# A change to a kernel

A Trainium2 kernel in raw Bass. Each change is traced through the code before it is run; then its result is given, and at the end why.

## The inputs

The reference program's inputs, by name, type and shape:

~~~text
x: float32 [64, 64, 1024]
itok_B_78_3631: int32 [64]
itok_B_0_7: int32 [64]
itok_B_2182_4065: int32 [64]
_lenS: int32 [64]
L0_cond_log_dt: float32 [64]
L0_cond_C: float32 [64, 64, 2]
L0_cond_log_A_real: float32 [64, 64]
L0_cond_A_imag: float32 [64, 64]
L0_cond_D: float32 [64]
L1_cond_W_sess: float32 [8, 64, 128]
L1_cond_b_sess: float32 [8, 128]
L1_cond_W2: float32 [128, 64]
L1_cond_b2: float32 [64]
~~~

## The kernel

This version passes the check below. Parts that the changes do not touch are left out, as marked.

~~~python
import math
from contextlib import ExitStack
import concourse.bass as bass
from concourse import mybir
# ... lines 5 to 10 stand in the diff
N = 64
HID, SESS = 128, 8
P = 128
CH = T // P
# ... lines 15 to 28 stand in the diff
    eng.wait_ge(sem, value)
def build_program(nc, x, len1, sid, len2, chans, log_dt, cc, log_a, a_imag, dskip, w_sess, b_sess, w2, b2, out):
    kr = nc.dram_tensor("kr", (C, KPAD), F32, kind="Internal").ap()
    x_rows = x.rearrange("b c t -> (b c) t")
    out_rows = out.rearrange("b c t -> (b c) t")
    toeplitz = bass.AP(kr.tensor, 0, [[KPAD, C], [1, P], [1, T]])
    ctx = ExitStack()
    early = ExitStack()
    late = ExitStack()
    with ctx:
        def sb(name, shape, dt=F32, where=ctx):
            return where.enter_context(nc.sbuf_tensor(name, shape, dt))
# ... lines 41 to 101 stand in the diff
        wbl = sb("wbl", [P, 2, 2, HID], F32R)
# ... lines 103 to 138 stand in the diff
        conv_done = sem("conv_done")
        y_done = sem("y_done")
        xn_loaded = [sem(f"xn_loaded{n}") for n in range(2)]
        ys_loaded = [sem(f"ys_loaded{n}") for n in range(2)]
        wg_loaded = [sem(f"wg_loaded{n}") for n in range(2)]
        wb_zero = sem("wb_zero")
        wbh_done = sem("wbh_done")
        wbl_done = sem("wbl_done")
        t2_done = sem("t2_done")
        xc_done = sem("xc_done")
        xch_done = sem("xch_done")
# ... lines 150 to 155 left out
        out_done = sem("out_done")
        stored = [sem(f"stored{n}") for n in range(2)]
        block = ctx.enter_context(nc.Block())
        STEPS = 2 * PAIRS
        def steps_of(eng, step):
            for k in (2, 3):
                step(-1, k)
            for k in range(4):
                step(0, k)
            with eng.Fori(1, STEPS // 4 - 1) as i:
                for k in range(4):
# ... lines 167 to 226 stand in the diff
                sp.dma_start(ys[:, m % 2, :, :].rearrange("p i n -> p (i n)"),
                             y[:, bass.ds(q, 1), :, :, :].rearrange("p q i b c -> p (q i b c)")
                             ).then_inc(ys_loaded[m % 2], 16)
                need(sp, xc_done, i * 4 + (2 * m - 2))
                sp.dma_start(xin[:, m % 2, :], x_rows[bass.ds(i * (2 * P) + m * P, P), :]
# ... lines 232 to 238 stand in the diff
                sp.wait_ge(out_done, i * 4 + (2 * m + 2))
                sp.dma_start(out_rows[bass.ds(i * (2 * P) + m * P, P), :], z[:, m % 2, :]
# ... lines 241 to 246 stand in the diff
                for m in range(2):
                    if not isinstance(i, int) or 2 * i + m + 2 < PAIRS:
                        load_pair(i, m + 2)
                    if not isinstance(i, int) or 2 * i + m > 0:
                        store_pair(i - (1 - m), 1 - m)
            moves2(0)
            with sp.Fori(1, PAIRS // 2 - 1) as i:
                moves2(i)
            moves2(PAIRS // 2 - 1)
            store_pair(PAIRS // 2 - 1, 1)
            for n in range(2):
                sp.wait_ge(stored[n], 16 * (PAIRS // 2))
        @block.gpsimd
        def _(pool):
            nc.gpsimd.memset(dplace[:], 0.0)
            nc.gpsimd.memset(zrow[:], 0.0).then_inc(d_zero, 1)
            nc.gpsimd.memset(ones[:], 1.0).then_inc(ident_done, 1)
            pool.wait_ge(ident_done, 1)
            nc.gpsimd.affine_select(out=ident[:], in_=ones[:], compare_op=ALU.is_equal, fill=0.0, base=0,
                                    pattern=[[-1, P]], channel_multiplier=1).then_inc(ident_done, 1)
            nc.gpsimd.iota(exps_i[:, 0, :], pattern=[[-1, RAD]], base=RAD - 1, channel_multiplier=0).then_inc(iota_done, 1)
            nc.gpsimd.iota(exps_i[:, 1, :], pattern=[[-RAD, RAD]], base=RAD * (RAD - 1),
                           channel_multiplier=0).then_inc(iota_done, 1)
            nc.gpsimd.iota(time_i[:], pattern=[[P, CH]], base=P - 1, channel_multiplier=-1).then_inc(iota_done, 1)
            nc.gpsimd.iota(row_i[:], pattern=[[1, T]], base=0, channel_multiplier=0).then_inc(iota_done, 1)
            for n in range(2):
                pool.wait_ge(iota_done, 4 + n)
                nc.gpsimd.iota(chan_i[n * C:(n + 1) * C, :], pattern=[[0, 1]], base=0,
# ... lines 275 to 280 stand in the diff
                pool.wait_ge(z_done, i * 4 + (k + 1))
                half = slice((k % 2) * HALF, (k % 2 + 1) * HALF)
                m = (k // 2) % 2
                nc.gpsimd.tensor_tensor(z[:, m, half], z[:, m, half], xc[:, m, half], ALU.add).then_inc(out_done, 1)
            for k in range(4):
                step(0, k)
            with pool.Fori(1, STEPS // 4 - 1) as i:
                for k in range(4):
                    step(i, k)
            for k in range(4):
# ... lines 291 to 333 stand in the diff
                need(act, mm1_done, i * 4 + (2 * m - 2))
                q = i * 2 + m
                for b in range(2):
                    part = slice(b * C, (b + 1) * C)
                    nc.scalar.activation(wbh[part, m % 2, b, :], wg[part, m % 2, :], ACT.Copy,
                                         scale=cmask[part, bass.ds(q, 1)]).then_inc(wbh_done, 1)
            act.wait_ge(wb_zero, 4)
            def step(i, k):
                if isinstance(i, int) and 4 * i + k == -2:
                    split_sess(0, 0)
                if exists(i, k) and k % 2 == 0 and exists(i, k + 2):
                    split_sess(i, k // 2 + 1)
                if exists(i, k + 2):
                    act.wait_ge(xc_done, i * 4 + (k + 3))
                    need(act, mm1_done, i * 4 + (k + 1))
                    m = ((k + 2) // 2) % 2
                    half = slice((k % 2) * HALF, (k % 2 + 1) * HALF)
                    nc.scalar.copy(xch[:, k % 2, :], xc[:, m, half]).then_inc(xch_done, 1)
                if exists(i, k + 1):
                    n = (k + 1) % 2
                    act.wait_ge(tables_done, 1)
                    act.wait_ge(mm1_done, i * 4 + (k + 2))
                    need(act, mm2_done, i * 4 + k)
                    for b in range(2):
                        col = i * 4 + (2 * ((k + 1) // 2) + b)
                        nc.scalar.activation(hid[:, n, b, :], ps_h[:, n, b, :], ACT.Gelu,
                                             bias=bias_t[:, bass.ds(col, 1)]).then_inc(hid_done, 1)
            steps_of(act, step)
        @block.vector
        def _(dve):
            steps = [0]
            def link(ins):
# ... lines 366 to 373 stand in the diff
                nc.vector.memset(phase[part, 1:2], v + 0.25)
# ... lines 375 to 384 stand in the diff
            link(TS(s[10], s[2], 0.5, 0.25, ALU.mult, ALU.add))
            TS(s[9], s[10], MAGIC, -MAGIC, ALU.add, ALU.add)
            link(TS(s[8], s[8], -MAGIC, None, ALU.add))
            STT(s[3], s[2], 0.5, s[8], ALU.mult, ALU.subtract)
            TT(s[4], s[10], s[9], ALU.subtract).then_inc(red_half, 1)
            TT(s[11], s[0], s[0], ALU.mult)
            link(TT(s[12], ai[:], ai[:], ALU.mult))
            link(TT(s[11], s[11], s[12], ALU.add))
            link(nc.vector.reciprocal(s[11], s[11]))
            dve.wait_ge(sin_half, 2)
            link(TS(s[12], s[5], -1.0, 1.0, ALU.mult, ALU.add))
            link(nc.vector.reciprocal(s[12], s[12]))
            STT(s[13], s[5], 2.0, s[12], ALU.mult, ALU.mult)
            STT(s[14], s[6], 2.0, s[6], ALU.mult, ALU.mult)
            link(STT(s[15], s[6], 2.0, s[7], ALU.mult, ALU.mult))
            TS(s[12], s[14], -1.0, 1.0, ALU.mult, ALU.add)
            link(STT(s[16], s[13], 1.0, s[15], ALU.add, ALU.mult))
            link(TT(s[12], s[13], s[12], ALU.mult))
            link(TT(s[12], s[12], s[14], ALU.subtract))
            TT(s[13], c_re, s[12], ALU.mult)
            TT(s[14], c_im, s[16], ALU.mult)
            TT(s[15], c_re, s[16], ALU.mult)
            link(TT(s[17], c_im, s[12], ALU.mult))
            TT(s[13], s[13], s[14], ALU.subtract)
            link(TT(s[15], s[15], s[17], ALU.add))
            TT(s[12], s[13], s[0], ALU.mult)
            TT(s[14], s[15], ai[:], ALU.mult)
            TT(s[16], s[13], ai[:], ALU.mult)
            link(TT(s[17], s[15], s[0], ALU.mult))
            TT(s[14], s[14], s[12], ALU.subtract)
            link(TT(s[16], s[16], s[17], ALU.add))
            for n in range(2):
                part = slice(n * N, (n + 1) * N)
                sign = 1.0 - 2.0 * n
                nc.vector.tensor_copy(stack[:, 0, part], s[2])
                nc.vector.tensor_copy(stack[:, 1, part], s[1])
                STT(stack[:, 2, part], s[14], 2.0 * sign, s[11], ALU.mult, ALU.mult)
                STT(stack[:, 3, part], s[16], -2.0 * sign, s[11], ALU.mult, ALU.mult).then_inc(stack_done, 1)
# ... lines 423 to 494 stand in the diff
                nc.vector.tensor_tensor(
# ... lines 496 to 518 stand in the diff
            def split_sess(i, m):
                dve.wait_ge(wbh_done, i * 4 + (2 * m + 2))
                q = i * 2 + m
                for b in range(2):
                    part = slice(b * C, (b + 1) * C)
                    last = nc.vector.scalar_tensor_tensor(
                        wbl[part, m % 2, b, :], wg[part, m % 2, :], cmask[part, bass.ds(q, 1)],
                        wbh[part, m % 2, b, :], ALU.mult, ALU.subtract)
                last.then_inc(wbl_done, 1)
            def step(i, k):
                hf = k % 2
                half = slice(hf * HALF, (hf + 1) * HALF)
                if exists(i, k + 2):
# ... lines 532 to 535 left out
                    need(dve, out_done, i * 4 + (k - 1))
                    nc.vector.tensor_tensor(
                        xc[:, m, half].rearrange("p (i t) -> p i t", t=P),
                        ps_t[:, hf, :].rearrange("p (i t) -> p i t", t=P)[:, :, ::-1],
                        xin[:, m, half].rearrange("p (i t) -> p i t", t=P), ALU.add).then_inc(xc_done, 1)
                if isinstance(i, int) and 4 * i + k == -2:
# ... lines 542 to 544 left out
                if exists(i, k):
                    need(dve, z_done, i * 4 + (k - 1))
                    q = i * 2 + k // 2
                    nc.vector.tensor_scalar(tmask[:, hf, :], row_t[:, half], len2_p[:, bass.ds(q, 1)], None,
                                            ALU.is_lt).then_inc(tmask_done, 1)
                if exists(i, k + 2):
                    m = ((k + 2) // 2) % 2
                    dve.wait_ge(xch_done, i * 4 + (k + 3))
                    nc.vector.tensor_tensor(xcl[:, hf, :], xc[:, m, half], xch[:, hf, :],
                                            ALU.subtract).then_inc(xcl_done, 1)
                if exists(i, k):
# ... lines 556 to 558 left out
                    if hf == 0:
                        need(dve, stored[m], i * 16 + 0)
                    nc.vector.scalar_tensor_tensor(z[:, m, half], ps_y[:, hf, :], b2_col[:], tmask[:, hf, :],
                                                   ALU.add, ALU.mult).then_inc(z_done, 1)
            dve.wait_ge(in_late, 64)
            steps_of(dve, step)
        @block.tensor
        def _(pe):
            def transpose_x(i, m):
                pe.wait_ge(x_loaded[m % 2], i * 32 + (32 * (m // 2) + 32))
                need(pe, xl_done, i * 2 + m)
                for j in range(CH):
# ... lines 571 to 618 stand in the diff
                if exists(i, k + 2):
                    hf, m = k % 2, ((k + 2) // 2) % 2
                    if hf == 0:
                        pe.wait_ge(ys_loaded[m], i * 16 + (16 * ((k + 2) // 4) + 16))
                    need(pe, xc_done, i * 4 + (k + 1))
                    for j in range(4):
                        last = nc.tensor.transpose(ps_t[:, hf, j * P:(j + 1) * P], ys[:, m, 4 * hf + j, :], ident[:])
                    last.then_inc(t2_done, 1)
                if exists(i, k + 1):
                    hf, m = (k + 1) % 2, ((k + 1) // 2) % 2
                    pe.wait_ge(xcl_done, i * 4 + (k + 2))
                    pe.wait_ge(wbl_done, i * 2 + ((k + 1) // 2 + 1))
                    need(pe, hid_done, i * 8 + 2 * k)
                    for b in range(2):
                        for t, (w, v) in enumerate(((wbh, xch), (wbh, xcl), (wbl, xch))):
                            last = nc.tensor.matmul(ps_h[:, hf, b, :], w[:, m, b, :], v[:, hf, :],
                                                    start=(t == 0), stop=(t == 2))
                    last.then_inc(mm1_done, 1)
                if exists(i, k):
                    hf = k % 2
                    pe.wait_ge(hid_done, i * 8 + (2 * k + 2))
                    need(pe, z_done, i * 4 + (k - 1))
                    for b in range(2):
                        last = nc.tensor.matmul(ps_y[b * C:(b + 1) * C, hf, :], w2_s[:], hid[:, hf, b, :],
                                                start=True, stop=True)
                    last.then_inc(mm2_done, 1)
            steps_of(pe, step)
_INS = ["x", "itok_B_78_3631", "itok_B_0_7", "itok_B_2182_4065", "_lenS", "L0_cond_log_dt", "L0_cond_C",
        "L0_cond_log_A_real", "L0_cond_A_imag", "L0_cond_D", "L1_cond_W_sess", "L1_cond_b_sess", "L1_cond_W2",
        "L1_cond_b2"]
def kernel(**inputs):
# ... lines 650 to 656 stand in the diff
        arrays[f"in_{name}"] = a
        args.append(nc.dram_tensor(f"in_{name}", a.shape, mybir.dt.from_np(a.dtype), kind="ExternalInput").ap())
    args.append(nc.dram_tensor("out_0", (B, C, T), F32, kind="ExternalOutput").ap())
    x, len1, sid, len2, chans, log_dt, cc, log_a, a_imag, dskip, w_sess, b_sess, w2, b2, out = args
    build_program(nc, x, len1, sid, len2, chans, log_dt, cc, log_a, a_imag, dskip, w_sess, b_sess, w2, b2, out)
    r = run_bass_kernel_spmd(nc, [arrays], core_ids=[0])
    return r.results[0]["out_0"]
~~~

## The check

Each version is built for the chip and then run in the instruction-level simulator with its race detector on. The run must end, and the outputs must be finite and agree with the reference within bounds. A version can fail by a data race, a semaphore race, a deadlock, NaN or inf, wrong values, a read of memory that it has not written, or a refusal by the build. The simulator fills memory that was never written with NaN and refuses most reads of bytes that still belong to an earlier tile.

## Change 1, to the kernel above

~~~diff
--- before.py
+++ after.py
@@ -5,6 +5,7 @@
 F32 = mybir.dt.float32
 F32R = mybir.dt.float32r
 I32 = mybir.dt.int32
+F16 = mybir.dt.float16
 ALU = mybir.AluOpType
 ACT = mybir.ActivationFunctionType
 B, C, T = 64, 64, 1024
@@ -15,14 +16,18 @@
 PAIRS = C // 2
 HALF = T // 2
 RAD = 32
-LAG0 = 3
+FAR = 5
+NEAR0 = T - P * FAR
+WSLOTS = 4
 KPAD = T + P
 QUAD = 4
-GROUPS = 4
-GC = C // GROUPS
+BODIES = C // QUAD
+AHEAD = 2
 MAGIC = 1.5 * 2.0 ** 23
 TURN = 6.283185
 INV_TURN = 1.0 / (2.0 * math.pi)
+LN2_HI = 0.693359375
+LN2_LO = math.log(2.0) - LN2_HI
 def need(eng, sem, value):
     if isinstance(value, int) and value <= 0:
         return
@@ -41,61 +46,64 @@
         def sem(name):
             return ctx.enter_context(nc.semaphore(name))
         ident = sb("ident", [P, P])
-        ones = sb("ones", [P, P])
-        time_i = sb("time_i", [P, CH], I32)
-        time_rev = sb("time_rev", [P, CH])
         mask1 = sb("mask1", [P, CH, B])
-        row_i = sb("row_i", [P, T], I32)
-        row_t = sb("row_t", [P, T])
-        chan_i = sb("chan_i", [P, 1], I32)
-        chan_of = sb("chan_of", [P, 1])
-        ints = sb("ints", [P, 4, B], I32)
-        ints_f = sb("ints_f", [P, 4, B])
+        row_t = sb("row_t", [P, T], F16)
+        sids = sb("sids", [1, B], I32)
         len2_p = sb("len2_p", [P, PAIRS])
         cmask = sb("cmask", [P, PAIRS])
-        sess_i = sb("sess_i", [SESS, 1], I32)
-        sess_of = sb("sess_of", [SESS, 1])
-        onehot = sb("onehot", [SESS, B])
-        bs = sb("bs", [SESS, HID])
         bias_t = sb("bias_t", [P, B])
         w2_s = sb("w2_s", [HID, C])
         b2_col = sb("b2_col", [P, 1])
         xin = sb("xin", [P, 2, T])
+        ones = sb("ones", [P, P], where=early)
+        row_i = sb("row_i", [P, T], I32, where=early)
+        time_i = sb("time_i", [P, CH], I32, where=early)
+        time_rev = sb("time_rev", [P, CH], where=early)
+        chan_i = sb("chan_i", [P, 1], I32, where=early)
+        chan_of = sb("chan_of", [P, 1], where=early)
+        ints = sb("ints", [P, 4, B], I32, where=early)
+        ints_f = sb("ints_f", [P, 4, B], where=early)
+        sess_i = sb("sess_i", [SESS, 1], I32, where=early)
+        sess_of = sb("sess_of", [SESS, 1], where=early)
+        onehot = sb("onehot", [SESS, B], where=early)
+        bs = sb("bs", [SESS, HID], where=early)
         la = sb("la", [C, N], where=early)
         ai = sb("ai", [C, N], where=early)
         ccs = sb("ccs", [C, N, 2], where=early)
         ld = sb("ld", [C, 1], where=early)
+        power = sb("power", [C, 1], I32, where=early)
+        tiny = sb("tiny", [C, 4], where=early)
         dt_c = sb("dt_c", [C, 1], where=early)
-        small = sb("small", [C, 20, N], where=early)
+        small = sb("small", [C, 18, N], where=early)
         stack = sb("stack", [C, 4, P], where=early)
-        par = sb("par", [P, 4, C], where=early)
         exps_i = sb("exps_i", [P, 2, RAD], I32, where=early)
-        exps = sb("exps", [P, 2, RAD], where=early)
-        phase = sb("phase", [P, 4], where=early)
-        mag1 = sb("mag1", [P, C, RAD], where=early)
-        mag2 = sb("mag2", [P, C, RAD], where=early)
-        turns = sb("turns", [P, 2, GC, RAD], where=early)
-        nearest = sb("nearest", [P, 3, GC, RAD], where=early)
-        wave = sb("wave", [P, 3, GC, RAD], where=early)
-        e1 = sb("e1", [P, 2, GC, RAD], where=early)
-        e2 = sb("e2", [P, 2, GC, RAD], where=early)
-        dplace = sb("dplace", [P, C // QUAD, RAD], where=early)
-        krow = sb("krow", [P, GROUPS, GC // QUAD, RAD], where=early)
         zrow = sb("zrow", [C, P], where=early)
         early.close()
         y = sb("y", [P, PAIRS, CH, 2, C])
-        wf = sb("wf", [P, 2, T], where=late)
-        wh = sb("wh", [P, 2, T], F32R, where=late)
-        wl = sb("wl", [P, 2, T], F32R, where=late)
-        xh = sb("xh", [P, 2, 2, LAG0 + CH, B], F32R, where=late)
-        xl = sb("xl", [P, 2, 2, LAG0 + CH, B], F32R, where=late)
+        par = sb("par", [P, 4, C], where=late)
+        exps = sb("exps", [P, 2, RAD], where=late)
+        phase = sb("phase", [P, 4], where=late)
+        mag = sb("mag", [P, 2, C, RAD], where=late)
+        turns = sb("turns", [P, 2, QUAD, RAD], where=late)
+        nearest = sb("nearest", [P, 3, QUAD, RAD], where=late)
+        wave = sb("wave", [P, 3, QUAD, RAD], where=late)
+        e1 = sb("e1", [P, QUAD, RAD], where=late)
+        e2 = sb("e2", [P, QUAD, RAD], where=late)
+        dplace = sb("dplace", [P, BODIES, RAD], where=late)
+        krow = sb("krow", [P, RAD], where=late)
+        wf = sb("wf", [P, WSLOTS, T], where=late)
+        wh = sb("wh", [P, 2, T - NEAR0], F32R, where=late)
+        wl = sb("wl", [P, 2, T - NEAR0], F32R, where=late)
+        xh = sb("xh", [P, 2, 2, CH, B], F32R, where=late)
+        xl = sb("xl", [P, 2, 2, CH, B], F32R, where=late)
+        xf = sb("xf", [P, 2, 2, 1 + CH - FAR, B], where=late)
         late.close()
         ys = sb("ys", [P, 2, CH, P])
         xc = sb("xc", [P, 2, T])
         xch = sb("xch", [P, 2, HALF], F32R)
         xcl = sb("xcl", [P, 2, HALF], F32R)
         hid = sb("hid", [P, 2, 2, HALF])
-        tmask = sb("tmask", [P, 2, HALF])
+        tmask = sb("tmask", [P, 2, HALF], F16)
         z = sb("z", [P, 2, T])
         wg = sb("wg", [P, 2, HID])
         wbh = sb("wbh", [P, 2, 2, HID], F32R)
@@ -103,36 +111,44 @@
         ps_t = ctx.enter_context(nc.psum_tensor("ps_t", [P, 2, 512], F32))
         ps_y = ctx.enter_context(nc.psum_tensor("ps_y", [P, 2, 512], F32))
         ps_h = ctx.enter_context(nc.psum_tensor("ps_h", [P, 2, 2, 512], F32))
-        in_small = sem("in_small")
+        in_ld = sem("in_ld")
+        in_la = sem("in_la")
+        in_ai = sem("in_ai")
         in_ints = sem("in_ints")
+        in_sids = sem("in_sids")
         in_late = sem("in_late")
         in_d = sem("in_d")
         ident_done = sem("ident_done")
         iota_done = sem("iota_done")
         d_zero = sem("d_zero")
         chain = sem("chain")
-        dt_done = sem("dt_done")
+        abs_done = sem("abs_done")
         red_half = sem("red_half")
         sin_half = sem("sin_half")
         stack_done = sem("stack_done")
         par_t = sem("par_t")
+        par_done = sem("par_done")
         mag_arg = sem("mag_arg")
+        mag_rest = sem("mag_rest")
         mag_done = sem("mag_done")
+        maker = sem("maker")
         wave_arg = sem("wave_arg")
         wave_done = sem("wave_done")
+        sum_done = sem("sum_done")
         e_done = sem("e_done")
         k_done = sem("k_done")
         krow_done = sem("krow_done")
         k_pad = sem("k_pad")
-        k_stored = [sem(f"k_stored{g}") for g in range(GROUPS)]
+        k_stored = sem("k_stored")
         onehot_done = sem("onehot_done")
         bias_mm = sem("bias_mm")
         tables_done = sem("tables_done")
         x_zero = sem("x_zero")
         x_loaded = [sem(f"x_loaded{n}") for n in range(2)]
-        w_loaded = [sem(f"w_loaded{n}") for n in range(2)]
+        w_loaded = [sem(f"w_loaded{n}") for n in range(WSLOTS)]
         xt_done = sem("xt_done")
         xh_done = sem("xh_done")
+        xf_done = sem("xf_done")
         xl_done = sem("xl_done")
         wh_done = sem("wh_done")
         wl_done = sem("wl_done")
@@ -167,60 +183,69 @@
                     step(i, k)
             for k in range(4):
                 step(STEPS // 4 - 1, k)
+        def rounds_of(eng, body):
+            body(0)
+            with eng.Fori(1, BODIES - AHEAD) as i:
+                body(i)
+            for i in range(BODIES - AHEAD, BODIES):
+                body(i)
+        def makes(i):
+            return not isinstance(i, int) or i < BODIES - AHEAD
         def exists(i, k):
             return not isinstance(i, int) or 0 <= 4 * i + k < STEPS
         @block.sync
         def _(sp):
-            sp.dma_start(ld[:], log_dt.rearrange("(h a) -> h a", a=1)).then_inc(in_small, 16)
-            sp.dma_start(la[:], log_a).then_inc(in_small, 16)
-            sp.dma_start(ai[:], a_imag).then_inc(in_small, 16)
-            sp.dma_start(ccs[:], cc).then_inc(in_small, 16)
-            for n, v in enumerate((len1, len2, chans, sid)):
-                sp.dma_start(ints[:, n, :], bass.AP(v.tensor, 0, [[0, P], [1, B]])).then_inc(in_ints, 16)
+            sp.dma_start(ld[:], log_dt.rearrange("(h a) -> h a", a=1)).then_inc(in_ld, 16)
+            sp.dma_start(la[:], log_a).then_inc(in_la, 16)
             def load_x(i, m):
                 need(sp, xt_done, i * 2 + (m - 1))
                 for h in range(2):
                     src = x[:, bass.ds(i * 4 + (2 * m + h), 1), :].rearrange("b c t -> (b c) t")
                     sp.dma_start(xin[h * B:(h + 1) * B, m % 2, :], src).then_inc(x_loaded[m % 2], 16)
             def load_w(i, k):
-                need(sp, wl_done, i * 4 + (k - 1))
+                need(sp, conv_done, i * 4 + (k - WSLOTS + 1))
                 src = toeplitz[bass.ds(i * 4 + k, 1)].rearrange("h s c -> (h s) c")
-                sp.dma_start(wf[:, k % 2, :], src).then_inc(w_loaded[k % 2], 16)
+                sp.dma_start(wf[:, k % WSLOTS, :], src).then_inc(w_loaded[k % WSLOTS], 16)
+            def store_kernels(j):
+                sp.wait_ge(krow_done, j + 1)
+                dst = kr[bass.ds(j * QUAD, QUAD), 0:T].rearrange("h (a b) -> h a b", b=RAD)
+                for q in range(QUAD):
+                    sp.dma_start(dst[q], krow[RAD * q:RAD * (q + 1), :]).then_inc(k_stored, 16)
             load_x(0, 0)
+            for n, v in enumerate((len1, len2, chans, sid)):
+                sp.dma_start(ints[:, n, :], bass.AP(v.tensor, 0, [[0, P], [1, B]])).then_inc(in_ints, 16)
+            sp.dma_start(sids[:], sid.rearrange("(a b) -> a b", a=1)).then_inc(in_sids, 16)
             load_x(0, 1)
             sp.wait_ge(d_zero, 1)
             for q in range(QUAD):
                 sp.dma_start(dplace[RAD * q + RAD - 1:RAD * q + RAD, :, RAD - 1:RAD],
-                             bass.AP(dskip.tensor, q, [[C, 1], [QUAD, C // QUAD], [1, 1]]),
+                             bass.AP(dskip.tensor, q, [[C, 1], [QUAD, BODIES], [1, 1]]),
                              allow_slow_non_contiguous=True).then_inc(in_d, 16)
             sp.dma_start(kr[:, T:KPAD], zrow[:]).then_inc(k_pad, 16)
             sp.dma_start(bs[:], b_sess).then_inc(in_late, 16)
             sp.dma_start(w2_s[:], w2).then_inc(in_late, 16)
             for n in range(2):
                 sp.dma_start(b2_col[n * C:(n + 1) * C, :], b2.rearrange("(s a) -> s a", a=1)).then_inc(in_late, 16)
-            for g in range(GROUPS):
-                sp.wait_ge(krow_done, g + 1)
-                for q in range(QUAD):
-                    dst = bass.AP(kr.tensor, (GC * g + q) * KPAD, [[RAD, RAD], [QUAD * KPAD, GC // QUAD], [1, RAD]])
-                    sp.dma_start(dst, krow[RAD * q:RAD * (q + 1), g, :, :]).then_inc(k_stored[g], 16)
+            load_x(0, 2)
             sp.wait_ge(k_pad, 16)
-            sp.wait_ge(k_stored[0], 16 * QUAD)
-            load_w(0, 0)
-            load_w(0, 1)
-            for g in range(1, GROUPS):
-                sp.wait_ge(k_stored[g], 16 * QUAD)
-            def loads1(i):
-                for m in range(2):
-                    if not isinstance(i, int) or 4 * i + 2 * m + 2 < C:
-                        load_w(i, 2 * m + 2)
-                    if not isinstance(i, int) or 4 * i + 2 * m + 4 < C:
-                        load_x(i, m + 2)
-                    if not isinstance(i, int) or 4 * i + 2 * m + 3 < C:
-                        load_w(i, 2 * m + 3)
-            loads1(0)
-            with sp.Fori(1, C // 4 - 1) as i:
-                loads1(i)
-            loads1(C // 4 - 1)
+            store_kernels(0)
+            sp.wait_ge(k_stored, 16 * QUAD)
+            for k in range(WSLOTS):
+                load_w(0, k)
+            store_kernels(1)
+            def body1(i):
+                if makes(i) or i < BODIES - 1:
+                    load_x(i, 3)
+                    sp.wait_ge(k_stored, i * (16 * QUAD) + 2 * 16 * QUAD)
+                    load_w(i, 4)
+                    load_w(i, 5)
+                if makes(i):
+                    load_x(i, 4)
+                    store_kernels(i + AHEAD)
+                if makes(i) or i < BODIES - 1:
+                    load_w(i, 6)
+                    load_w(i, 7)
+            rounds_of(sp, body1)
             def load_pair(i, m):
                 need(sp, t2_done, i * 4 + (2 * m - 2))
                 q = i * 2 + m
@@ -232,7 +257,7 @@
                              ).then_inc(xn_loaded[m % 2], 16)
                 need(sp, wbl_done, i * 2 + (m - 1))
                 for b in range(2):
-                    s = sp.value_load(ints[0:1, 3, bass.ds(i * 4 + (2 * m + b), 1)], min_val=0, max_val=SESS - 1)
+                    s = sp.value_load(sids[0:1, bass.ds(i * 4 + (2 * m + b), 1)], min_val=0, max_val=SESS - 1)
                     sp.dma_start(wg[b * C:(b + 1) * C, m % 2, :],
                                  w_sess[bass.ds(s, 1)].rearrange("s c n -> (s c) n")).then_inc(wg_loaded[m % 2], 16)
             def store_pair(i, m):
@@ -241,6 +266,7 @@
                              ).then_inc(stored[m % 2], 16)
             sp.wait_ge(xt_done, PAIRS)
             sp.wait_ge(y_done, C)
+            sp.wait_ge(in_sids, 16)
             load_pair(0, 0)
             load_pair(0, 1)
             def moves2(i):
@@ -275,6 +301,12 @@
                                channel_multiplier=1).then_inc(iota_done, 1)
             pool.wait_ge(iota_done, 6)
             nc.gpsimd.iota(sess_i[:], pattern=[[0, 1]], base=0, channel_multiplier=1).then_inc(iota_done, 1)
+            pool.wait_ge(par_done, 1)
+            rest = slice(AHEAD * QUAD, C)
+            count = C - AHEAD * QUAD
+            nc.gpsimd.tensor_tensor(
+                mag[:, :, rest, :], par[:, 1, rest].unsqueeze(1).unsqueeze(3).to_broadcast([P, 2, count, RAD]),
+                exps[:].unsqueeze(2).to_broadcast([P, 2, count, RAD]), ALU.mult).then_inc(mag_rest, 1)
             def step(i, k):
                 if not exists(i, k):
                     return
@@ -291,43 +323,49 @@
                 step(STEPS // 4 - 1, k)
         @block.scalar
         def _(act):
-            act.wait_ge(in_small, 64)
-            nc.scalar.activation(dt_c[:], ld[:], ACT.Exp).then_inc(dt_done, 1)
-            nc.scalar.activation(small[:, 0, :], la[:], ACT.Exp).then_inc(dt_done, 1)
+            act.dma_start(ai[:], a_imag).then_inc(in_ai, 16)
+            act.dma_start(ccs[:], cc).then_inc(in_ai, 16)
+            act.wait_ge(in_la, 16)
+            nc.scalar.activation(small[:, 0, :], la[:], ACT.Exp).then_inc(abs_done, 1)
             act.wait_ge(red_half, 1)
             nc.scalar.activation(small[:, 5, :], small[:, 1, :], ACT.Tanh, scale=0.5).then_inc(sin_half, 1)
             nc.scalar.activation(small[:, 6:8, :], small[:, 3:5, :], ACT.Sin, scale=TURN).then_inc(sin_half, 1)
+            first = slice(0, AHEAD * QUAD)
             act.wait_ge(mag_arg, 1)
-            nc.scalar.activation(mag1[:], mag1[:], ACT.Exp).then_inc(mag_done, 1)
-            act.wait_ge(mag_arg, 2)
-            nc.scalar.activation(mag2[:], mag2[:], ACT.Exp).then_inc(mag_done, 1)
-            for g in range(GROUPS):
-                for n in range(3):
-                    act.wait_ge(wave_arg, 3 * g + n + 1)
-                    nc.scalar.activation(wave[:, n], wave[:, n], ACT.Sin, scale=-TURN,
-                                         bias=phase[:, 3:4] if n == 2 else phase[:, 2:3]).then_inc(wave_done, 1)
+            nc.scalar.activation(mag[:, :, first, :], mag[:, :, first, :], ACT.Exp).then_inc(mag_done, 1)
+            def waves(j):
+                act.wait_ge(wave_arg, j * 2 + 1)
+                nc.scalar.activation(wave[:, 0:2], wave[:, 0:2], ACT.Sin, scale=-TURN, bias=phase[:, 2:3]
+                                     ).then_inc(wave_done, 1)
+                act.wait_ge(wave_arg, j * 2 + 2)
+                nc.scalar.activation(wave[:, 2], wave[:, 2], ACT.Sin, scale=-TURN, bias=phase[:, 3:4]
+                                     ).then_inc(wave_done, 1)
+            waves(0)
+            waves(1)
+            rest = slice(AHEAD * QUAD, C)
+            act.wait_ge(mag_rest, 1)
+            nc.scalar.activation(mag[:, :, rest, :], mag[:, :, rest, :], ACT.Exp).then_inc(mag_done, 1)
             def split_x(i, m):
                 act.wait_ge(xt_done, i * 2 + (m + 1))
                 need(act, conv_done, i * 4 + (2 * m - 2))
-                nc.scalar.copy(xh[:, m % 2, :, LAG0:, :],
-                               ps_t[:].rearrange("p n f -> p (n f)").rearrange("p (j h b) -> p h j b", h=2, b=B)
-                               ).then_inc(xh_done, 1)
+                xt = ps_t[:].rearrange("p n f -> p (n f)").rearrange("p (j h b) -> p h j b", h=2, b=B)
+                nc.scalar.copy(xh[:, m % 2], xt).then_inc(xh_done, 1)
+                nc.scalar.copy(xf[:, m % 2, :, 1:, :], xt[:, :, 0:CH - FAR, :]).then_inc(xf_done, 1)
             def split_w(i, k):
-                act.wait_ge(w_loaded[k % 2], i * 32 + (16 * (k // 2) + 16))
+                act.wait_ge(w_loaded[k % WSLOTS], i * 16 + (16 * (k // WSLOTS) + 16))
                 need(act, conv_done, i * 4 + (k - 1))
-                nc.scalar.copy(wh[:, k % 2, :], wf[:, k % 2, :]).then_inc(wh_done, 1)
+                nc.scalar.copy(wh[:, k % 2, :], wf[:, k % WSLOTS, NEAR0:]).then_inc(wh_done, 1)
             split_x(0, 0)
             split_w(0, 0)
             def body1(i):
                 for m in range(2):
                     split_w(i, 2 * m + 1)
-                    if not isinstance(i, int) or 2 * i + m + 1 < PAIRS:
+                    if makes(i) or 2 * i + m + 1 < PAIRS:
                         split_x(i, m + 1)
+                        if m == 0 and makes(i):
+                            waves(i + AHEAD)
                         split_w(i, 2 * m + 2)
-            body1(0)
-            with act.Fori(1, C // 4 - 1) as i:
-                body1(i)
-            body1(C // 4 - 1)
+            rounds_of(act, body1)
             def split_sess(i, m):
                 act.wait_ge(tables_done, 1)
                 act.wait_ge(wg_loaded[m % 2], i * 32 + (32 * (m // 2) + 32))
@@ -366,8 +404,7 @@
                 steps[0] += 1
                 ins.then_inc(chain, 1)
                 dve.wait_ge(chain, steps[0])
-            nc.vector.memset(xh[:, :, :, 0:LAG0, :].bitcast(F32), 0.0).then_inc(x_zero, 1)
-            nc.vector.memset(xl[:, :, :, 0:LAG0, :].bitcast(F32), 0.0).then_inc(x_zero, 1)
+            nc.vector.memset(xf[:, :, :, 0, :], 0.0).then_inc(x_zero, 1)
             for n, v in enumerate((0.25, 0.0)):
                 part = slice(n * N, (n + 1) * N)
                 nc.vector.memset(phase[part, 0:1], v)
@@ -375,10 +412,22 @@
                 nc.vector.memset(phase[part, 2:3], v * TURN)
                 last = nc.vector.memset(phase[part, 3:4], (v + 0.25) * TURN)
             link(last)
-            s = [small[:, n, :] for n in range(20)]
+            s = [small[:, n, :] for n in range(18)]
             c_re, c_im = ccs[:, :, 0], ccs[:, :, 1]
-            dve.wait_ge(dt_done, 2)
             TT, TS, STT = nc.vector.tensor_tensor, nc.vector.tensor_scalar, nc.vector.scalar_tensor_tensor
+            whole, rem, poly = tiny[:, 0:1], tiny[:, 1:2], tiny[:, 2:3]
+            dve.wait_ge(in_ld, 16)
+            link(TS(whole, ld[:], 1.0 / math.log(2.0), MAGIC, ALU.mult, ALU.add))
+            link(TS(whole, whole, -MAGIC, -126.0, ALU.add, ALU.max))
+            link(STT(rem, whole, -LN2_HI, ld[:], ALU.mult, ALU.add))
+            link(STT(rem, whole, -LN2_LO, rem, ALU.mult, ALU.add))
+            TS(power[:], whole, 127.0, 2.0 ** 23, ALU.add, ALU.mult)
+            link(TS(poly, rem, 1.0 / math.factorial(7), None, ALU.mult))
+            for n in range(6, 0, -1):
+                link(STT(poly, poly, 1.0 / math.factorial(n), rem, ALU.add, ALU.mult))
+            link(STT(dt_c[:], poly, 1.0, power[:].bitcast(F32), ALU.add, ALU.mult))
+            dve.wait_ge(in_ai, 32)
+            dve.wait_ge(abs_done, 1)
             TS(s[1], s[0], dt_c[:], -1.0, ALU.mult, ALU.mult)
             link(TS(s[2], ai[:], dt_c[:], INV_TURN, ALU.mult, ALU.mult))
             TS(s[8], s[2], 0.5, MAGIC, ALU.mult, ALU.add)
@@ -423,72 +472,75 @@
             dve.wait_ge(iota_done, 7)
             link(nc.vector.tensor_copy(exps[:], exps_i[:]))
             dve.wait_ge(par_t, 1)
-            link(nc.vector.tensor_copy(par[:], ps_h[:, 1, 0, 0:4 * C].rearrange("p (q h) -> p q h", q=4)))
-            def spread(q, hs):
-                return par[:, q, hs].unsqueeze(2).to_broadcast([P, hs.stop - hs.start, RAD])
-            def expo(n, count):
-                return exps[:, n, :].unsqueeze(1).to_broadcast([P, count, RAD])
-            every = slice(0, C)
-            TT(mag1[:], spread(1, every), expo(0, C), ALU.mult).then_inc(mag_arg, 1)
-            TT(mag2[:], spread(1, every), expo(1, C), ALU.mult).then_inc(mag_arg, 1)
-            for g in range(GROUPS):
-                hs = slice(GC * g, GC * (g + 1))
-                TT(turns[:, 0], spread(0, hs), expo(0, GC), ALU.mult)
-                link(TT(turns[:, 1], spread(0, hs), expo(1, GC), ALU.mult))
-                for n, (t, ph) in enumerate(((0, 0), (1, 0), (1, 1))):
-                    last = TS(nearest[:, n], turns[:, t], phase[:, ph:ph + 1], MAGIC, ALU.add, ALU.add)
-                link(last)
-                for n, t in enumerate((0, 1, 1)):
-                    STT(wave[:, n], nearest[:, n], MAGIC, turns[:, t], ALU.subtract, ALU.subtract
-                        ).then_inc(wave_arg, 1)
-                if g == 0:
-                    dve.wait_ge(mag_done, 2)
-                if g >= 2:
-                    dve.wait_ge(k_done, g - 1)
-                dve.wait_ge(wave_done, 3 * g + 1)
-                TT(e1[:, g % 2], wave[:, 0], mag1[:, hs], ALU.mult)
-                dve.wait_ge(wave_done, 3 * g + 3)
-                TT(wave[:, 1], wave[:, 1], spread(2, hs), ALU.mult)
-                link(TT(wave[:, 2], wave[:, 2], spread(3, hs), ALU.mult))
-                link(TT(wave[:, 1], wave[:, 1], wave[:, 2], ALU.add))
-                TT(e2[:, g % 2], wave[:, 1], mag2[:, hs], ALU.mult).then_inc(e_done, 1)
-                if g == 0:
-                    dve.wait_ge(in_ints, 64)
-                    nc.vector.tensor_copy(time_rev[:], time_i[:])
-                    nc.vector.tensor_copy(row_t[:], row_i[:])
-                    nc.vector.tensor_copy(chan_of[:], chan_i[:])
-                    nc.vector.tensor_copy(sess_of[:], sess_i[:])
-                    link(nc.vector.tensor_copy(ints_f[:], ints[:]))
-                    TT(mask1[:], time_rev[:].unsqueeze(2).to_broadcast([P, CH, B]),
-                       ints_f[:, 0, :].unsqueeze(1).to_broadcast([P, CH, B]), ALU.is_lt)
-                    TS(onehot[:], ints_f[0:SESS, 3, :], sess_of[:], None, ALU.is_equal).then_inc(onehot_done, 1)
-                    for n in range(2):
-                        part = slice(n * C, (n + 1) * C)
-                        own = ints_f[part].rearrange("p v (q b) -> p v q b", b=2)
-                        nc.vector.tensor_copy(len2_p[part, :], own[:, 1, :, n])
-                        last = TS(cmask[part, :], own[:, 2, :, n], chan_of[part, :], None, ALU.is_gt)
-                    link(last)
-                    dve.wait_ge(in_d, 64)
-                if g >= 1:
-                    finish_kernel = g - 1
-                    dve.wait_ge(k_done, g)
-                    TT(krow[:, finish_kernel], ps_h[:, 0, (g - 1) % 2, 0:P].rearrange("p (h b) -> p h b", b=RAD),
-                       dplace[:, GC // QUAD * (g - 1):GC // QUAD * g, :], ALU.add).then_inc(krow_done, 1)
-            g = GROUPS
-            dve.wait_ge(k_done, g)
-            TT(krow[:, g - 1], ps_h[:, 0, (g - 1) % 2, 0:P].rearrange("p (h b) -> p h b", b=RAD),
-               dplace[:, GC // QUAD * (g - 1):GC // QUAD * g, :], ALU.add).then_inc(krow_done, 1)
+            nc.vector.tensor_copy(par[:], ps_h[:, 1, 0, 0:4 * C].rearrange("p (q h) -> p q h", q=4)
+                                  ).then_inc(par_done, 1)
+            dve.wait_ge(par_done, 1)
+            first = AHEAD * QUAD
+            TT(mag[:, :, 0:first, :], par[:, 1, 0:first].unsqueeze(1).unsqueeze(3).to_broadcast([P, 2, first, RAD]),
+               exps[:].unsqueeze(2).to_broadcast([P, 2, first, RAD]), ALU.mult).then_inc(mag_arg, 1)
+            MAKER = 5
+            def angles(j):
+                own = par[:, 0, bass.ds(j * QUAD, QUAD)]
+                need(dve, e_done, j * 1)
+                TT(turns[:], own.unsqueeze(1).unsqueeze(3).to_broadcast([P, 2, QUAD, RAD]),
+                   exps[:].unsqueeze(2).to_broadcast([P, 2, QUAD, RAD]), ALU.mult).then_inc(maker, 1)
+                dve.wait_ge(maker, j * MAKER + 1)
+                TS(nearest[:, 0:2], turns[:], phase[:, 0:1], MAGIC, ALU.add, ALU.add).then_inc(maker, 1)
+                TS(nearest[:, 2], turns[:, 1], phase[:, 1:2], MAGIC, ALU.add, ALU.add).then_inc(maker, 1)
+                dve.wait_ge(maker, j * MAKER + 2)
+                STT(wave[:, 0:2], nearest[:, 0:2], MAGIC, turns[:], ALU.subtract, ALU.subtract).then_inc(wave_arg, 1)
+                dve.wait_ge(maker, j * MAKER + 3)
+                STT(wave[:, 2], nearest[:, 2], MAGIC, turns[:, 1], ALU.subtract, ALU.subtract).then_inc(wave_arg, 1)
+            def factors(j):
+                hs = bass.ds(j * QUAD, QUAD)
+                dve.wait_ge(wave_done, j * 2 + 2)
+                need(dve, k_done, j * 1)
+                for n in (1, 2):
+                    TT(wave[:, n], wave[:, n], par[:, n + 1, hs].unsqueeze(2).to_broadcast([P, QUAD, RAD]), ALU.mult
+                       ).then_inc(maker, 1)
+                TT(e1[:], wave[:, 0], mag[:, 0, hs, :], ALU.mult)
+                dve.wait_ge(maker, j * MAKER + 5)
+                TT(wave[:, 1], wave[:, 1], wave[:, 2], ALU.add).then_inc(sum_done, 1)
+                dve.wait_ge(sum_done, j + 1)
+                TT(e2[:], wave[:, 1], mag[:, 1, hs, :], ALU.mult).then_inc(e_done, 1)
+            def finish_kernels(j):
+                dve.wait_ge(k_done, j + 1)
+                need(dve, k_stored, j * (16 * QUAD))
+                TT(krow[:], ps_h[:, 0, 0, 0:RAD], dplace[:, bass.ds(j, 1), :].rearrange("p j b -> p (j b)"), ALU.add
+                   ).then_inc(krow_done, 1)
+            angles(0)
+            dve.wait_ge(mag_done, 1)
+            factors(0)
+            dve.wait_ge(in_d, 64)
+            angles(1)
+            finish_kernels(0)
+            factors(1)
+            finish_kernels(1)
+            dve.wait_ge(in_ints, 64)
+            nc.vector.tensor_copy(time_rev[:], time_i[:])
+            nc.vector.tensor_copy(row_t[:], row_i[:])
+            nc.vector.tensor_copy(chan_of[:], chan_i[:])
+            nc.vector.tensor_copy(sess_of[:], sess_i[:])
+            link(nc.vector.tensor_copy(ints_f[:], ints[:]))
+            TT(mask1[:], time_rev[:].unsqueeze(2).to_broadcast([P, CH, B]),
+               ints_f[:, 0, :].unsqueeze(1).to_broadcast([P, CH, B]), ALU.is_lt)
+            TS(onehot[:], ints_f[0:SESS, 3, :], sess_of[:], None, ALU.is_equal).then_inc(onehot_done, 1)
+            for n in range(2):
+                part = slice(n * C, (n + 1) * C)
+                own = ints_f[part].rearrange("p v (q b) -> p v q b", b=2)
+                nc.vector.tensor_copy(len2_p[part, :], own[:, 1, :, n])
+                last = TS(cmask[part, :], own[:, 2, :, n], chan_of[part, :], None, ALU.is_gt)
+            link(last)
             dve.wait_ge(bias_mm, 1)
             nc.vector.tensor_copy(bias_t[:], ps_h[:, 1, 1, 0:B]).then_inc(tables_done, 1)
             def split_x(i, m):
                 dve.wait_ge(xh_done, i * 2 + (m + 1))
                 nc.vector.tensor_tensor(
-                    xl[:, m % 2, :, LAG0:, :],
-                    ps_t[:].rearrange("p n f -> p (n f)").rearrange("p (j h b) -> p h j b", h=2, b=B),
-                    xh[:, m % 2, :, LAG0:, :], ALU.subtract).then_inc(xl_done, 1)
+                    xl[:, m % 2], ps_t[:].rearrange("p n f -> p (n f)").rearrange("p (j h b) -> p h j b", h=2, b=B),
+                    xh[:, m % 2], ALU.subtract).then_inc(xl_done, 1)
             def split_w(i, k):
                 dve.wait_ge(wh_done, i * 4 + (k + 1))
-                nc.vector.tensor_tensor(wl[:, k % 2, :], wf[:, k % 2, :], wh[:, k % 2, :],
+                nc.vector.tensor_tensor(wl[:, k % 2, :], wf[:, k % WSLOTS, NEAR0:], wh[:, k % 2, :],
                                         ALU.subtract).then_inc(wl_done, 1)
             def keep_y(i, k):
                 dve.wait_ge(conv_done, i * 4 + (k + 1))
@@ -496,23 +548,29 @@
                     y[:, :, :, :, bass.ds(i * 4 + k, 1)].rearrange("p q i b c -> p i q (b c)"),
                     ps_y[:, k % 2, :].rearrange("p (i q b) -> p i q b", i=CH, b=2),
                     mask1[:].rearrange("p i (q b) -> p i q b", b=2), ALU.mult).then_inc(y_done, 1)
-            for g in range(GROUPS):
-                dve.wait_ge(k_stored[g], 16 * QUAD)
-            dve.wait_ge(k_pad, 16)
             split_x(0, 0)
             split_w(0, 0)
+            dve.wait_ge(k_pad, 16)
             def body1(i):
                 for m in range(2):
+                    if not (isinstance(i, int) and i == 0 and m == 0):
+                        keep_y(i, 2 * m - 1)
                     split_w(i, 2 * m + 1)
+                    if m == 0 and makes(i):
+                        if isinstance(i, int) and i == 0:
+                            dve.wait_ge(mag_done, 2)
+                        angles(i + AHEAD)
+                    if makes(i) or 2 * i + m + 1 < PAIRS:
+                        split_x(i, m + 1)
+                    if m == 1 and makes(i):
+                        finish_kernels(i + AHEAD)
                     keep_y(i, 2 * m)
-                    if not isinstance(i, int) or 2 * i + m + 1 < PAIRS:
-                        split_x(i, m + 1)
+                    if m == 0 and makes(i):
+                        factors(i + AHEAD)
+                    if makes(i) or 2 * i + m + 1 < PAIRS:
                         split_w(i, 2 * m + 2)
-                    keep_y(i, 2 * m + 1)
-            body1(0)
-            with dve.Fori(1, C // 4 - 1) as i:
-                body1(i)
-            body1(C // 4 - 1)
+            rounds_of(dve, body1)
+            keep_y(BODIES - 1, 3)
             for t in (wbh, wbl):
                 for b in range(2):
                     nc.vector.memset(t[(1 - b) * C:(2 - b) * C, :, b, :].bitcast(F32), 0.0).then_inc(wb_zero, 1)
@@ -571,48 +629,50 @@
                     last = nc.tensor.transpose(ps_t[:, j // 4, (j % 4) * P:(j % 4 + 1) * P],
                                                xin[:, m % 2, j * P:(j + 1) * P], ident[:])
                 last.then_inc(xt_done, 1)
+            def kernels(j):
+                pe.wait_ge(e_done, j + 1)
+                need(pe, krow_done, j * 1)
+                for q in range(QUAD):
+                    last = nc.tensor.matmul(ps_h[RAD * q:RAD * (q + 1), 0, 0, 0:RAD], e2[:, q, :], e1[:, q, :],
+                                            start=True, stop=True)
+                last.then_inc(k_done, 1)
             pe.wait_ge(ident_done, 2)
             transpose_x(0, 0)
             pe.wait_ge(stack_done, 2)
             for q in range(4):
                 last = nc.tensor.transpose(ps_h[:, 1, 0, q * C:(q + 1) * C], stack[:, q, :], ident[0:C, 0:C])
             last.then_inc(par_t, 1)
-            for g in range(GROUPS):
-                pe.wait_ge(e_done, g + 1)
-                if g >= 2:
-                    pe.wait_ge(krow_done, g - 1)
-                for h in range(GC):
-                    q, col = h % QUAD, h // QUAD
-                    last = nc.tensor.matmul(ps_h[RAD * q:RAD * (q + 1), 0, g % 2, col * RAD:(col + 1) * RAD],
-                                            e2[:, g % 2, h, :], e1[:, g % 2, h, :], start=True, stop=True)
-                last.then_inc(k_done, 1)
+            kernels(0)
+            kernels(1)
             pe.wait_ge(onehot_done, 1)
             pe.wait_ge(in_late, 64)
             nc.tensor.matmul(ps_h[:, 1, 1, 0:B], bs[:], onehot[:], start=True, stop=True).then_inc(bias_mm, 1)
             def conv(i, k):
                 n, h, xs = k % 2, k % 2, (k // 2) % 2
                 pe.wait_ge(wl_done, i * 4 + (k + 1))
+                pe.wait_ge(xf_done, i * 2 + (k // 2 + 1))
                 pe.wait_ge(xl_done, i * 2 + (k // 2 + 1))
                 need(pe, y_done, i * 4 + (k - 1))
-                for d in range(CH):
-                    first = min(d, CH - 4)
-                    src = slice(LAG0 + first - d, LAG0 + CH - d)
-                    cols = slice(T - P * (d + 1), T - P * d)
+                for d in range(FAR):
+                    cols = slice(T - NEAR0 - P * (d + 1), T - NEAR0 - P * d)
                     for t, (w, v) in enumerate(((wh, xh), (wh, xl), (wl, xh))):
-                        last = nc.tensor.matmul(ps_y[:, n, first * B:], w[:, n, cols], v[:, xs, h, src, :],
-                                                start=(d == 0 and t == 0), stop=(d == CH - 1 and t == 2))
+                        nc.tensor.matmul(ps_y[:, n, d * B:], w[:, n, cols], v[:, xs, h, 0:CH - d, :],
+                                         start=(d == 0 and t == 0), stop=False)
+                for d in range(FAR, CH):
+                    first = min(d, CH - 2)
+                    last = nc.tensor.matmul(ps_y[:, n, first * B:], wf[:, k % WSLOTS, T - P * (d + 1):T - P * d],
+                                            xf[:, xs, h, 1 + first - d:1 + CH - d, :], start=False, stop=(d == CH - 1))
                 last.then_inc(conv_done, 1)
-            pe.wait_ge(x_zero, 2)
+            pe.wait_ge(x_zero, 1)
             def body1(i):
                 for m in range(2):
+                    if makes(i) or 2 * i + m + 1 < PAIRS:
+                        transpose_x(i, m + 1)
                     conv(i, 2 * m)
-                    if not isinstance(i, int) or 2 * i + m + 1 < PAIRS:
-                        transpose_x(i, m + 1)
                     conv(i, 2 * m + 1)
-            body1(0)
-            with pe.Fori(1, C // 4 - 1) as i:
-                body1(i)
-            body1(C // 4 - 1)
+                    if m == 0 and makes(i):
+                        kernels(i + AHEAD)
+            rounds_of(pe, body1)
             pe.wait_ge(xl_done, PAIRS)
             pe.wait_ge(y_done, C)
             def step(i, k):
@@ -650,7 +710,7 @@
     import numpy as np
     import concourse.bacc as bacc
     from concourse.bass_utils import run_bass_kernel_spmd
-    nc = bacc.Bacc("TRN2", target_bir_lowering=False, num_devices=1)
+    nc = bacc.Bacc("TRN2", target_bir_lowering=False, num_devices=1, dynamic_dma_scratch_size=8192)
     arrays, args = {}, []
     for name in _INS:
         a = np.ascontiguousarray(inputs[name])
~~~

### Trace

1. Hunks in order.
 - Constants: F16, `FAR = 5`, `NEAR0 = 384`, `WSLOTS = 4`, `BODIES = 16`, `AHEAD = 2`.
 - SBUF: `row_t` and `tmask` become F16. `sids` and `xf` are new. Many buffers move to `early` or `late`, `mag` replaces `mag1`/`mag2`, and `krow` becomes one slot.
 - Semaphores: `in_ld`, `in_la`, `in_ai`, `in_sids`, `par_done`, `mag_rest`, `maker`, `sum_done`, one `k_stored`, four `w_loaded`, `xf_done`.
 - sync: inputs are reordered, kernel stores run per group of four channels inside the rounds, and `wf` has four slots.
 - gpsimd: makes the rest of `mag`.
 - scalar: `waves(j)`, plus a second PSUM copy in `split_x`.
 - vector: exp by polynomial, then `angles`, `factors`, `finish_kernels` inside the rounds.
 - tensor: `kernels(j)`, a near/far `conv`, and the transpose moved before `conv`.
 - host: DMA scratch of 8192.

2. Space, in bytes per partition.
 - Persistent: ident 512, mask1 2048, row_t 2048, sids 256, len2_p 128, cmask 128, bias_t 256, w2_s 256, b2_col 32, xin 8192, giving 13856. `y` is 32\*8\*2\*64\*4 = 131072, so 144928.
 - Late: par 1024, exps 256, phase 32, mag 16384, turns 1024, nearest 1536, wave 1536, e1+e2 1024, dplace 2048, krow 128, wf 16384, wh+wl 10240, xh+xl 16384, xf 4096, giving 72096.
 - Total 217024. With an 8192 scratch the limit is about 221,000, so about 4,000 are left. After `late.close()` the second phase takes about 48 KB in the same place. It fits.

3. Does `y` overwrite live early buffers? The early set is about 16 KB and lies under `y`. The first `keep_y(0, 0)` follows `bias_mm` (bs, onehot), `k_pad` (zrow), `par_t` (stack) and the vector engine's own copies of ints, row_i and time_i. The session read now uses `sids`, which is persistent and guarded by `in_sids` 16. Nothing live is hit.

4. Numerics of `conv`. Near d=0 uses weight columns 512:640 and d=4 uses 0:128, within 640. Far d=5: `first` 5, `xf` 1:4, three blocks into columns 320:512. d=6: `xf` 1:3. d=7: `first` 6, `xf` 0:2, with block 0 zeroed by the memset and `x_zero`. `xf` holds blocks 0..2 at 1..3. The first matmul starts over the whole bank. Shapes agree.

5. F16 masks: `row_t` holds integers to 1023, exact in fp16, and `tmask` holds 0 or 1. The polynomial uses 2^whole through `(whole+127)*2**23` into int32, exact. `factors` maps n=1 to par 2 and n=2 to par 3, as the removed code did.

6. Kernel ring.
 - `maker` gets 3 in `angles` and 2 in `factors`: for j=0 1..5, for j=1 6..10, matching `j * MAKER + 1/2/3/5`.
 - `wave` reuse: `need(dve, e_done, j * 1)`. `e1`/`e2` reuse: `need(dve, k_done, j * 1)`. PSUM reuse: `need(pe, krow_done, j * 1)`. `krow` reuse: `k_stored` at 64j.
 - The sync wait at i=0 is 128, after stores 0 and 1. At i=1 it is 192, before channels 8 and 9. At i=14 it is 1024, all 64 stores. Each total has only its own DMAs outstanding.

7. Does round 0 stall? PE: transpose 1, conv 0, conv 1, kernels(2), transpose 2. DVE: split_w 1, angles(2), split_x 1, keep_y 0, factors(2), split_w 2. ACT: split_w 1, split_x 1, waves(2), split_w 2. Sync: load_x 3 (`xt_done` 2), `k_stored` 128, load_w 4 (`conv_done` 1), load_w 5 (`conv_done` 2), load_x 4 (`xt_done` 3), store 2. Each wait has its producer ahead. In round 14 `makes` is false on all engines and the remaining loads match. No cycle appears.

8. `wf` slot reuse: `load_w(0, 4)` waits `conv_done` 1. conv(0, 0) waited for `wl_done` 1, so both split reads and the far matmul reads of slot 0 are over.

9. `mag`: GpSimd multiplies the rest after `par_done`, ACT takes it after `mag_rest`, and DVE waits `mag_done` 2 before factors(2). GpSimd operands are all SBUF. In order.

10. The new PSUM reader: `nc.scalar.copy(xh[:, m % 2], xt).then_inc(xh_done, 1)`, then `nc.scalar.copy(xf[:, m % 2, :, 1:, :], xt[:, :, 0:CH - FAR, :]).then_inc(xf_done, 1)`. Who holds back the next overwrite of `ps_t` until the second copy has read? `transpose_x` waits only for `x_loaded` and `need(pe, xl_done, i * 2 + m)`. `xl_done` comes from DVE `split_x`, whose wait is `dve.wait_ge(xh_done, i * 2 + (m + 1))`. That covers only the first copy.

11. Is there an indirect edge at the first trip? For transpose_x(0, 1), the last earlier PE waits are `e_done` 2, `krow_done` 1, `onehot_done`, `in_late` and `x_zero`. The ACT work behind `e_done` 2 is waves(1), which precedes split_x(0, 0). `xl_done` 1 carries `xh_done` 1 only. The `xf_done` wait stands in `conv`, and conv(0, 0) now comes after this transpose. The removed order had the transpose after `conv(i, 2 * m)`. No edge exists.

12. Middle trips. For transpose_x(i, 2), kernels(i+2) comes before it and waits on `e_done`, which needs waves(i+2), issued by ACT after the `xf` copy of split_x(i, 1). That one is ordered. For transpose_x(i, 1), the needed copy is the `xf` copy of pair 2i, but the last PE wait is conv(i-1, 3), with `xf_done` at 2i and `wl_done` at 4i, both met before pair 2i's copy. Unordered again, each round.

13. Overlap in memory: the `xf` copy reads blocks 0..2 of `ps_t`, columns 0..383 of the first bank. The transpose for j=0..2 writes those same columns on all 128 partitions. A write against a read, on two engines. By rough time the short ACT copy probably ends before the 1024-element DVE subtraction, so values may be intact; no semaphore says so.

14. A second unordered pair: the same `xf` copy and the DVE subtraction both start after the `xh` copy and read the first bank of `ps_t`. The Trainium skill's PSUM page counts ScalarE-read with VectorE-read on one bank and quadrant as a collision.

15. Weighing: space, values, ring counts and progress hold. The `ps_t` overwrite against the `xf` read lacks an edge from the first trip, and the concurrent bank reads share its cause. The version is expected to be stopped for a data race on `ps_t`. What remains open is whether a detector that sees the copy finish in time still reports it.

Verdict before the run: it fails with a data race (chance of passing: 14 in 100).

### Result

The version failed with a data race.

~~~text
PsumBankConflict: PSUM bank conflict (core 0): DVE READ(ps_t) and the earlier Activation READ(ps_t) both use PSUM bank 0, partitions 0-31, and nothing orders them: the earlier instruction is Activation instruction #13 and engine DVE is only synchronized with Activation instructions through #12.
Prior Instruction I-614 : ACT TensorCopy out=[dt.float32@xf_set+64:[[1024, 128], [256, 2], [1, 192]]] in=[dt.float32@ps_t_set:[[1024, 128], [64, 2], [128, 3], [1, 64]]]  update:S[xf_done]++1
Current Instruction I-1092 : DVE TensorTensor wait:S[xh_done]>=1 out=[dt.float32r@xl_set:[[2048, 128], [1, 1024]]] in=[dt.float32@ps_t_set:[[1024, 128], [64, 2], [128, 8], [1, 64]], dt.float32r@xh_set:[[2048, 128], [1, 1024]]] op=AluOpType.subtract  update:S[xl_done]++1
~~~

## Trying a fix

Steps 10 and 14 found it. Activation #13, I-614, is the `xf` copy; I-1092, DVE's subtraction, waits `S[xh_done]>=1`, which synchronizes only through #12. Both read `ps_t` bank 0. The repair tried here puts `xf_done` before the subtraction; `xl_done` then carries that order to the next `transpose_x`.

~~~diff
--- before.py
+++ after.py
@@ -536,4 +536,5 @@
             def split_x(i, m):
                 dve.wait_ge(xh_done, i * 2 + (m + 1))
+                dve.wait_ge(xf_done, i * 2 + (m + 1))
                 nc.vector.tensor_tensor(
                     xl[:, m % 2], ps_t[:].rearrange("p n f -> p (n f)").rearrange("p (j h b) -> p h j b", h=2, b=B),
~~~

Each `split_x` on scalar raises `xf_done` once, so the count matches `xh_done`. The scalar copy waits for nothing that the waiting vector instruction has yet to produce, so no cycle arises. The next `transpose_x` is ordered too, because `xl_done` follows the new wait. No space changes. The remaining risk is a second fault behind this early stop, in the rolling kernel ring or the phase change; the printed counts there agree. Chance of passing: 79 in 100.

The patched version passed the check.

The run confirms the cure in the simulator; the patched version was not run on a chip. VectorE's subtraction now follows both scalar reads, and `xl_done` carries that order to PE. Given up is the chance that the `xf` copy and the subtraction overlap, which the bank rule forbids anyway. ScalarE being strict FIFO, the `xh_done` wait beside the new one and `pe.wait_ge(xf_done, ...)` in `conv` are now redundant. Putting the `xf` copy ahead of the `xh` copy is another place to mend.

## Why change 1 failed

The deciding rule is that accesses by two engines to one PSUM bank and quadrant must be ordered, reads included. It is stated by the message and by the Trainium skill's PSUM page. The kernel before the change had a single ScalarE read of `ps_t` there, whose increment released VectorE.

A chip could be harmed too, if the two reads overlap in time: that page measured such a pair as `PSUM_COLLISION` with mostly wrong data.

The trace in hindsight. The verdict before the run was right. Steps 10, 11 and 14 hold and decide the case.

Step 15 put the transpose overwrite of `ps_t` first, and the checker met the read pair of step 14. The overwrite shares the cause and its ordering gap stands in the printed lines, but no run reported it. The patched version has neither fault, since `xl_done` now follows both ScalarE reads.

Step 15's open doubt is settled for the read pair: the message goes by missing order between instructions. The space total of 217024 bytes recounts correctly. The patched version makes no change to space, to the kernel ring's arithmetic or to the `xf` slices, and it passed, which supports steps 2, 4 and 6.

To carry over. When a change adds a second read of a PSUM tile after the instruction whose semaphore releases another engine to that bank, check that the release covers the new read, even if the other engine only reads.
